# A change to a kernel

A Trainium2 kernel in raw Bass. Each change is traced through the code before it is run; then its result is given, and at the end why.

## The kernel

This version passes the check below. Parts that the changes do not touch are left out, as marked.

~~~python
from contextlib import ExitStack
import concourse.bass as bass
from concourse import mybir
F32 = mybir.dt.float32
F32R = mybir.dt.float32r
BF16 = mybir.dt.bfloat16
I32 = mybir.dt.int32
U32 = mybir.dt.uint32
ET = mybir.EngineType
ALU = mybir.AluOpType
ACT = mybir.ActivationFunctionType
AX = mybir.AxisListType
P = 128
BANK = 512
TAPS = 4
TOP_K = 2
LN_EPS = 1e-5
RMS_EPS = 1.1920929e-07
GATE_EPS = 1e-9
A_FLOOR = -200.0
LOG1P_TERMS = 8
AHEAD = 5
HALO_AT = 2
LAG = 16
COMPUTE_SEMAPHORES = (
# ... lines 26 to 36 left out
    def __init__(self, engine, semaphores):
        self.engine, self.semaphores, self.had = engine, semaphores, {}
    def wait_ge(self, name, value):
        if value > self.had.get(name, 0):
            self.had[name] = value
            self.engine.wait_ge(self.semaphores[name], value)
class BankOrder:
    def __init__(self, banks, uses):
        self.banks, self.uses = banks, uses
        self.place = {use: n for n, use in enumerate(uses)}
    def bank(self, *use):
        return self.banks[self.place[use] % len(self.banks)]
    def before(self, *use):
        n = self.place[use] - len(self.banks)
        return self.uses[n] if n >= 0 else None
def mamba_moe(nc, xT_d, x_d, w_in_d, conv_w_d, conv_b_d, norm_w_d, w_out_d, dt_bias_d, a_log_d,
              d_skip_d, router_d, rms_w_d, w1_d, w2_d, out_d):
    D = xT_d.shape[0]
    TOK = xT_d.shape[1]
    NB = 8
    NC = TOK // P
    CPB = NC // NB
    NT = NC // 4
    TPB = NT // NB
    NH = dt_bias_d.shape[1]
    DI = norm_w_d.shape[1] * P
    HD = DI // NH
    NBLK = conv_b_d.shape[1]
    NE = w1_d.shape[1] // (2 * P)
    NR = router_d.shape[1]
    HB = 2
    NSH = (NE - NR) * HB
    W = 4 * P
    W_IN = w_in_d.shape[1]
    REGION = TOK + P
    SLOT_TILES = (TOP_K * TOK + NR * (P - 1)) // P
    GROUPS = -(-SLOT_TILES // 4)
    NOWHERE = TOP_K * TOK
    ROW = D + 1
    FIRST, LAST = -AHEAD, NC + LAG + 4
    STEPS = ((0, CPB), (CPB, 2 * CPB), (2 * CPB, NC))
    DT_CHAIN = 18
    TURNS = (STEPS[0], STEPS[1], (2 * CPB, 5 * CPB), (5 * CPB, NC))
    GATE_STEPS = 13
    EARLY_EXPERTS, EARLY_ROWS, EARLY_STEPS = 20, 23, 25
    TABLE_EXPERTS, TABLE_ROWS = 27, 34
    NA, NM = 8, 12
    EARLY = (TOP_K * NA * 4 * P - NR * (P - 1)) // P // 8 * 8
    EARLY_GROUPS = EARLY // 4
    LAST_A, LAST_M = (((TOP_K * n * 4 * P + NR * (P - 1)) // P - 1) // 4 for n in (NA, NM))
    ROUTED_AT = [NC + 2, *range(NC + 3, NC + 13, 2), *range(NC + 13, LAST)]
    FILL_AT = EARLY_GROUPS - 2
    TAIL_FROM = LAST_A + 5
    TAIL_BESIDE = min(NM, GROUPS - TAIL_FROM)
    assert TAIL_FROM + NA >= LAST_M + 5
    DT_PARTS = {-3: (STEPS[1], (NC - 8, NC)), **{i - 1: ((c0, c0 + 8),) for i, c0 in enumerate(reversed(range(STEPS[2][0], NC - 8, 8)))}}
    STEPS_FROM = {-2: 1, max(DT_PARTS) + 1: 2}
    DECAYS_AT = {-2: 0, max(DT_PARTS): 1, 11: 2}
    dispatched = nc.dram_tensor("dispatched", [(NR + 1) * REGION, D + 1], F32, kind="Internal").ap()
    decay_rows = nc.dram_tensor("decay_rows", [NC * NH, P], F32, kind="Internal").ap()
    returned = nc.dram_tensor("returned", [TOP_K * TOK, D], F32, kind="Internal").ap()
    def at(i, lo, n):
        return 0 <= i - lo < n
    def due(i, n):
        t = (i - n) // 4
        return t if (i - n) % 4 == 0 and 0 <= t < NT else None
    def steps_range(c):
        return 0 if c < STEPS[0][1] else 1 if c < STEPS[1][1] else 2
    def kept_upto(c):
        return c + 1 - (c // CPB + 1)
    def shared_units(i):
        return [i - LAG] if 0 <= i - LAG < NC + 4 else []
    def conv_unit(i, ahead):
        u = i + ahead
        return u if 0 <= u < NT * NBLK else None
    def slot_tiles(gr):
        return range(4 * gr, min(4 * gr + 4, SLOT_TILES))
    def pairs_of(gr):
        return range(2 * gr, (slot_tiles(gr)[-1] // 2) + 1)
    def tiles_upto(gr, ring):
        return 4 * (gr // ring) + len(slot_tiles(gr))
    def routed_step(i):
        return ROUTED_AT.index(i) if i in ROUTED_AT else None
    GROUPS_IN_LOOP = len(ROUTED_AT) - 2
    def tail_step(gr):
        return gr - TAIL_FROM if 0 <= gr - TAIL_FROM < TAIL_BESIDE else None
    TAIL_SETS = [(t, t + 2) for t in range(0, NT - 2, 2)] + [(NT - 2, NT - 1), (NT - 1, NT)]
    def turns_of(group):
        return [n for n, (c0, c1) in enumerate(TURNS) if STEPS[group][0] <= c0 < STEPS[group][1]]
# ... lines 126 to 162 left out
    with ExitStack() as ctx:
        def sb(name, shape, dt=F32):
            return ctx.enter_context(nc.sbuf_tensor(name, shape, dt))
# ... lines 166 to 188 left out
        expert_no_t = sb("expert_no", [P, NR])
        expert_no_i = sb("expert_no_i", [P, NR], I32)
        expert_no = expert_no_t[:]
        total_a = sb("total_a", [P, NR])
        totals = sb("totals", [P, 2, NR])
        a_rate = sb("a_rate", [P, NH])
        dt = sb("dt", [P, NC, NH])
        a_log_step = sb("a_log_step", [P, NC, NH])
# ... lines 197 to 207 left out
        x_third = sb("x_third", [P, DI // P, W])
        def xbcT(t, k):
            if k < DI // P:
                return x_third[:, k] if t % 3 == 2 else xbcT_area[:, t % 3, k]
            return xbcT_area[:, t % 2, k]
# ... lines 213 to 215 left out
        mix = [sb(f"mix{i}", [P, NH, P]) for i in range(2)]
# ... lines 217 to 220 left out
        y_carried = sb("y_carried", [P, DI])
        y_inside = sb("y_inside", [P, DI])
# ... lines 223 to 233 left out
        rows = [sb(f"rows{i}", [P, TOP_K, 4, ROW]) for i in range(3)]
# ... lines 235 to 250 left out
        NHID = 2 * NSH - 1
        hid = [sb(f"hid{i}", [P, W]) for i in range(NHID)]
        dt_raw, dt_s, dt_p, dt_q = (hid[i][:, 0:NC * NH].rearrange("p (c h) -> p c h", h=NH) for i in range(4))
        banks = [ctx.enter_context(nc.psum_tensor(f"bank{i}", [P, BANK], F32)) for i in range(8)]
        act_ring, dve_ring = BankOrder(banks[0:3], act_uses), BankOrder(banks[3:6], dve_uses)
        proj_bank, down_bank = banks[6], banks[7]
        def carver(area):
            at = [0]
            def carve(n):
                at[0] += n
                return area[:, at[0] - n:at[0]]
            return carve, at
        slots_in = [sb(f"slots_in{i}", [P, 4, ROW]) for i in range(7)]
        carve, used = carver(xT[:])
# ... lines 265 to 268 left out
        AREA_UNITS = 4 * -(-used[0] // W)
        carve, _ = carver(raw[:].rearrange("p k i -> p (k i)"))
        hidden_r = [carve(W) for _ in range(4)]
        carve, _ = carver(xT[:, 12 * W:16 * W])
        picked = [[carve(W) for _ in range(TOP_K)] for _ in range(2)] + [[hid[2 * i + k][:] for k in range(TOP_K)] for i in range(3)]
        picked = [[a.rearrange("p (c d) -> p c d", c=4) for a in pair] for pair in picked]
        fill_row = sb("fill_row", [P, NR], I32)
        count_i = sb("count_i", [P, 2 * NR], I32)
        TPE, TP = EARLY // 8, -(-(SLOT_TILES - EARLY) // 8)
        tile_no = sb("tile_no", [TP, 8])
        tile_no_i = sb("tile_no_i", [TP, 8], I32)
        expert_early = sb("expert_early", [TPE, 8], I32)
        row_early = sb("row_early", [TPE, 8], I32)
        expert_late = sb("expert_late", [TP, 8], I32)
        row_late = sb("row_late", [TP, 8], I32)
        early_of, ceil_a = (sb(n, [P, NR]) for n in ("early_of", "ceil_a"))
        seg_row, seg_len = (sb(n, [P, 3, NR]) for n in ("seg_row", "seg_len"))
        carve, _ = carver(raw[:].rearrange("p k i -> p (k i)"))
        lower_a = carve(NR * NR).rearrange("p (a b) -> p a b", a=NR)
        past_a, in_a = (carve(8 * NR)[0:TPE, :].rearrange("p (n r) -> p n r", r=NR) for _ in range(2))
        rows_a, full_a, base_a, end_a, row_base_a = (carve(NR) for _ in range(5))
        t_expert_a, t_row_a = (carve(8)[0:TPE, :] for _ in range(2))
        carve, _ = carver(x_third[:].rearrange("p n i -> p (n i)"))
        lower = carve(NR * NR).rearrange("p (a b) -> p a b", a=NR)
        before = carve(3 * NR * NR).rearrange("p (s a b) -> p s a b", s=3, a=NR)
        seg_base, seg_end, seg_row0 = (carve(3 * NR).rearrange("p (s r) -> p s r", s=3) for _ in range(3))
        seg_sum = carve(3)
        in_any, t_segment, t_wrap, t_row = (carve(8)[0:TP, :] for _ in range(4))
        carve, _ = carver(mix[0][:].rearrange("p h i -> p (h i)"))
        is_past = carve(24 * NR)[0:TP, :].rearrange("p (n r) -> p n r", r=3 * NR)
        rows_all, tiles_all = (carve(2 * NR).rearrange("p (s r) -> p s r", s=2) for _ in range(2))
        carve, _ = carver(mix[1][:].rearrange("p h i -> p (h i)"))
        is_in = carve(24 * NR)[0:TP, :].rearrange("p (n r) -> p n r", r=3 * NR)
        span = CPB * P
        small_params = (
            ("dt_bias", dt_bias[:], dt_bias_d), ("a_log", a_log[:], a_log_d), ("d_skip", d_skip[:], d_skip_d),
# ... lines 305 to 313 left out
        S = {n: ctx.enter_context(nc.semaphore(n)) for n in (*COMPUTE_SEMAPHORES, *dma_semaphores)}
        block = ctx.enter_context(nc.Block())
        N_CONSTS = 20
# ... lines 317 to 321 left out
        def released(use):
            kind, n = use
            return {
                "sums": ("chunk_decays", n + 1), "turn": ("rows_copied", n + 1), "z": ("z_silu", n + 1),
                "xb": ("bt", n + 1), "xbc": ("xbc_raw", 2 * n + 2), "gT": ("gT_copied", n + 1), "hidden": ("hidden_silu", n + 1),
                "xnT": ("xnT_copied", n + 1), "routed": ("routed_silu", n + 1),
                "router": ("logits", n + 1), "rank": ("rows_taken", 6 * n + 2), "out": ("y_sum", kept_upto(n)) if n % CPB else ("gated", n + 1),
                "slotsT": ("slots_turned", n + 1), "down": ("routed_out", n + 1),
                "gram": ("state", n - 1) if n >= 2 else ("mix", n + 1),
            }[kind]
        def regs_of(engine, table, n, width, hi):
            _, vals = nc.values_load_multi_w_load_instructions(
                table[n // 8:n // 8 + 1, 0:width], engines=(engine,), min_val=0, max_val=hi,
                skip_runtime_bounds_check_because="worked out from counts")
            return vals
        def experts_of(on, engine, gr):
            if gr < EARLY_GROUPS:
                on.wait_ge("early_table", EARLY_EXPERTS)
                return regs_of(engine, expert_early, 4 * gr, 8, NR - 1)
            on.wait_ge("table", TABLE_EXPERTS)
            return regs_of(engine, expert_late, 4 * gr - EARLY, 8, NR - 1)
        def xbc_free(on, t, k):
            t -= 3 if k < DI // P else 2
            if t >= 0:
                on.wait_ge("y_out" if k != 2 else "gram", 4 * t + 4)
                if k < 3:
                    on.wait_ge("token_major", 4 * t + 4)
        @block.sync
        def sync_program(e):
# ... lines 351 to 358 left out
            on.wait_ge("consts", N_CONSTS)
            e.dma_start(dispatched[NR * REGION:NR * REGION + P, :], filler[:]).then_inc(S["filler_region"], 16)
            def rows_out(n):
                c0, c1 = TURNS[n]
                on.wait_ge("rows_copied", n + 1)
                e.dma_start(decay_rows[c0 * NH:c1 * NH, :], decay_turned[0:(c1 - c0) * NH, n, :]).then_inc(S["decay_rows"], 16)
# ... lines 365 to 375 left out
            def pick(m):
                b = m % len(picked)
                on.wait_ge("routed_added", 5 * (m - len(picked) + 1))
                for k in range(TOP_K):
                    src = returned[k * TOK + m * W:k * TOK + (m + 1) * W, :].rearrange("(c p) d -> p c d", p=P)
                    e.dma_start(picked[b][k], src).then_inc(S[f"picked{b}"], 16)
            def store(u):
                on.wait_ge("x2", 4 * (u + 1))
                e.dma_start(out_d[:, 4 * u:4 * u + 4, :], x[:, 4 * u:4 * u + 4, :]).then_inc(S["stored"], 16)
            def all_returned(upto_group):
                for b in range(len(slots_out)):
                    on.wait_ge(f"returned{b}", 16 * sum(len(slot_tiles(gr)) for gr in range(b, upto_group, len(slots_out))))
            picks_beside = min(NM, GROUPS - len(slots_in) - LAST_A)
            assert LAST_A + NA >= LAST_M
            on.wait_ge("dispatched0", NA // 2 * 8 * 16)
            on.wait_ge("dispatched1", NA // 2 * 8 * 16)
            on.wait_ge("early_table", EARLY_ROWS)
            for gr in range(GROUPS):
                if gr == 1:
                    on.wait_ge("mix", NC)
                    e.dma_start(w1_routed, w1_v[:, 0:NR]).then_inc(S["w1r_loaded"], 16)
                if gr == 2:
                    on.wait_ge("y_out", NC)
                    e.dma_start(w2_routed, w2_d[:, 0:NR * HB * D].rearrange("p (e f) -> p e f", e=NR)).then_inc(S["w2r_loaded"], 16)
                if gr == FILL_AT:
                    on.wait_ge("filler_region", 16)
                    on.wait_ge("table", 1)
                    ends = regs_of(ET.SP, fill_row, 0, NR, NR * REGION)
                    zeros = dispatched[NR * REGION:NR * REGION + P, :].rearrange("(a b) w -> a (b w)", a=16)
                    for n in range(NR):
                        e.dma_start(dispatched[bass.ds(ends[n], P), :].rearrange("(a b) w -> a (b w)", a=16), zeros).then_inc(S["filled"], 16)
                if gr == EARLY_GROUPS:
                    on.wait_ge("dispatched1", (NT // 2) * 8 * 16)
                    on.wait_ge("dispatched0", (NT // 2) * 8 * 16)
                    on.wait_ge("filled", 16 * NR)
                    on.wait_ge("table", TABLE_ROWS)
                b = gr % len(slots_in)
                if gr >= len(slots_in):
# ... lines 414 to 420 left out
                if 0 <= m < picks_beside:
                    if m == 0:
                        on.wait_ge("down", NC)
                        all_returned(LAST_A + 1)
                    if m == NA:
                        all_returned(LAST_M + 1)
                    pick(m)
            stored = 0
            for m in range(picks_beside, NT):
                if m == NM:
                    all_returned(GROUPS)
                pick(m)
                store(stored)
                stored += 1
# ... lines 435 to 439 left out
        def pool_program(e):
            on = Once(e, S)
            def const(made):
                made.then_inc(S["consts"])
            const(e.memset(ones[:], 1.0))
            const(e.memset(neg_half[:], -0.5))
# ... lines 446 to 463 left out
            const(e.tensor_copy(ident_heads[:], ident[:].unsqueeze(1).to_broadcast([P, NH, P])))
            def power(dst, src, mul, add, signal, made):
                e.tensor_scalar(dst, src, mul, add, ALU.mult, ALU.add).then_inc(S[signal])
                on.wait_ge(signal, made + 1)
                e.tensor_tensor(dst, dst, neg_half[:, 0:src.shape[1]], ALU.pow).then_inc(S[signal])
            def halos(t, k, taps):
                on.wait_ge("conv", taps)
                two = slice(k, k + 2)
                if t % TPB == 0:
                    e.memset(raw[:, two, 0:TAPS - 1], 0.0).then_inc(S["halo"])
                else:
                    e.tensor_copy(raw[:, two, 0:TAPS - 1], raw[:, two, W:W + TAPS - 1]).then_inc(S["halo"])
            def scale_x(c):
                h = c % 2
                on.wait_ge("xdt", NH * c + NH)
                on.wait_ge("chunk_decays", 3 * steps_range(c) + 3)
                on.wait_ge("state_add", c - 1)
                e.tensor_tensor(xend[h][:].rearrange("p (n s e) -> p n s e", s=2, e=HD), xdt[c % len(xdt)][:].rearrange("p n (s e) -> p n s e", e=HD)[:, :, 0:3:2, :],
                                outof[:, c, :].rearrange("p (n s) -> p n s", s=2).unsqueeze(3).to_broadcast([P, DI // P, 2, HD]), ALU.mult).then_inc(S["xend"])
            def return_rows(gr):
                b, sb_ = gr % len(slots_out), gr % len(slots_in)
                on.wait_ge("routed_out", gr + 1)
                on.wait_ge(f"slots_in{sb_}", 16 * tiles_upto(gr, len(slots_in)))
                for n in range(len(slot_tiles(gr))):
                    e.indirect_dma_start(returned, bass.IndirectOffsetOnAxis(ap=slots_in[sb_][:, n, D:ROW].bitcast(U32), axis=0),
                                         slots_out[b][:, n * P:(n + 1) * P], None, bounds_check=NOWHERE - 1,
                                         oob_is_err=False).then_inc(S[f"returned{b}"], 16)
            def last_scales(s):
                for n, (t0, t1) in enumerate(TAIL_SETS):
                    if t1 == s + 1:
                        on.wait_ge("ln_stats", 8 * (NT + s) + 8)
                        on.wait_ge("shift", NT)
                        of = rstd[:, t0:t1, 0, :]
                        e.tensor_scalar(of, mv[:, 4 * t0:4 * t1, 1].rearrange("p (t c) -> p t c", c=4), 1.0, LN_EPS, ALU.mult, ALU.add).then_inc(S["rstd"])
                        on.wait_ge("rstd", 3 * NT + 2 * n + 1)
                        e.tensor_tensor(of, of, neg_half[:, 0:4 * (t1 - t0)].rearrange("p (t c) -> p t c", c=4), ALU.pow).then_inc(S["rstd"])
# ... lines 500 to 557 left out
            def act_bank(*use):
                if (was := act_ring.before(*use)) is not None:
                    on.wait_ge(*released(was))
                return act_ring.bank(*use)
            def dve_bank(*use):
                if (was := dve_ring.before(*use)) is not None:
                    on.wait_ge(*released(was))
                    if was[0] == "gram" and was[1] < NC:
                        on.wait_ge("mix", was[1] + 1)
                return dve_ring.bank(*use)
            def dt_raws(c0, c1):
                on.wait_ge("w_in_loaded", 16)
                on.wait_ge("dt_raw_added", 1 if c1 == NC else steps_range(c0))
                for c in reversed(range(c0, c1)):
                    on.wait_ge(f"xT{c // CPB}_loaded", 16)
                    e.matmul(down_bank[:, c * NH:c * NH + P], xT[:, c * P:(c + 1) * P], w_in[:, W_IN - P:], start=True, stop=True).then_inc(S["dt_raw"])
# ... lines 574 to 586 left out
            def turn_slots(gr):
                b = gr % len(slots_in)
                on.wait_ge(f"slots_in{b}", 16 * tiles_upto(gr, len(slots_in)))
                bank = dve_bank("slotsT", gr)
                for n in range(len(slot_tiles(gr))):
                    tr = e.transpose(bank[:, n * P:(n + 1) * P], slots_in[b][:, n, 0:D], ident[:])
                tr.then_inc(S["slotsT"])
            def routed_hidden(n2):
                bank = act_bank("routed", n2)
                for n in range(2 * n2, min(2 * n2 + 2, SLOT_TILES)):
                    gr, b = n // 4, n % len(w1_now)
                    on.wait_ge("w1_picked", n + 1)
                    on.wait_ge("slots_turned", gr + 1)
                    for k in range(HB):
                        off = (n % 2 * HB + k) * P
                        mm = e.matmul(bank[:, off:off + P], w1_now[b][:, k * P:(k + 1) * P], slotsT[gr % len(slotsT)][:, n % 4 * P:(n % 4 + 1) * P], start=True, stop=True)
                mm.then_inc(S["routed_hidden"])
# ... lines 604 to 753 left out
            def dt_exp(group):
                c0, c1 = STEPS[group]
                on.wait_ge("dt_step", DT_CHAIN * group + 1)
                e.activation(dt_s[:, c0:c1, :], dt_q[:, c0:c1, :], ACT.Exp).then_inc(S["dt_exp"])
# ... lines 758 to 770 left out
            def normalise(t, signal):
                for c in range(4):
                    e.activation(x[:, 4 * t + c, :], x[:, 4 * t + c, :], ACT.Identity, scale=rstd[:, t, 0, c:c + 1], bias=shift[:, t, 0, c:c + 1]).then_inc(S[signal])
            def routed_silu(gr):
                on.wait_ge("early_table", EARLY_STEPS)
                for n2 in pairs_of(gr):
                    on.wait_ge("routed_hidden", n2 + 1)
                    was = n2 - len(hidden_r)
                    if was >= 0:
                        on.wait_ge("routed_down", was // 2 + 1)
                    cols = slice(0, min(2, SLOT_TILES - 2 * n2) * HB * P)
                    e.activation(hidden_r[n2 % len(hidden_r)][:, cols], act_ring.bank("routed", n2)[:, cols], ACT.Silu).then_inc(S["routed_silu"])
            def by_token(s):
                scaled = (s,) if s < NM else (NM, NM + 1) if s == NM else (s + 1,)
                for m in scaled:
                    if m < NT:
                        b = m % len(picked)
                        on.wait_ge(f"picked{b}", 32 * (m // len(picked) + 1))
                        on.wait_ge("gate", GATE_STEPS)
                        for c in range(4):
                            e.activation(picked[b][1][:, c, :], picked[b][1][:, c, :], ACT.Copy, scale=pick_v[:, 4 * m + c, 1:2]).then_inc(S["second_scaled"])
                if 0 <= s - 2 < NT:
                    on.wait_ge("shift", NT + s - 1)
                    normalise(s - 2, "x2")
# ... lines 795 to 882 left out
        def vector_program(e):
# ... lines 884 to 942 left out
            def ln_stats(t, n):
                for c in range(4 * t, 4 * t + 4):
                    e.bn_stats(bn[:, c, :], x[:, c, :]).then_inc(S["ln_stats"])
                    yield
                for j, c in enumerate(range(4 * t, 4 * t + 4)):
                    on.wait_ge("ln_stats", 8 * n + j + 1)
                    e.bn_aggr(mv[:, c, :], bn[:, c, :]).then_inc(S["ln_stats"])
                    yield
            def ln_shift(t, norms, made):
                on.wait_ge("rstd", made)
                mean = mv[:, 4 * t:4 * t + 4, 0].unsqueeze(1).to_broadcast([P, norms, 4])
                e.scalar_tensor_tensor(shift[:, t, 0:norms], mean, -1.0, rstd[:, t, 0:norms], ALU.mult, ALU.mult).then_inc(S["shift"])
            def conv_taps(u):
                t, k = divmod(u, NBLK)
                r, o = raw[:, k], xbcT(t, k)
                on.wait_ge("xbc_raw", 2 * u + 2)
                on.wait_ge("halo", u // 2 + 1)
                for n in range(TAPS - 1):
                    on.wait_ge("conv", 3 * u + n if n else 0)
                    e.scalar_tensor_tensor(o, r[:, n:n + W], conv_w[:, k, TAPS - 1 - n:TAPS - n], o, ALU.mult, ALU.add).then_inc(S["conv"])
                    yield
            def gram_then_mix(c):
                b = c % len(decay_all)
                on.wait_ge(f"decay{b}_loaded", 16 * (c // len(decay_all) + 1))
                on.wait_ge("mix", c - 1)
                e.tensor_tensor_scan(flat(running[c % 2]), flat(decay_all[b]), flat(ident_heads[:]), 0.0, ALU.mult, ALU.add).then_inc(S["running"])
                yield
                on.wait_ge("gram", c + 1)
                on.wait_ge("running", c + 1)
                on.wait_ge("y_out", c - 1)
                e.tensor_tensor(mix[c % 2][:], running[c % 2], dve_ring.bank("gram", c)[:, DI:DI + P].unsqueeze(1).to_broadcast([P, NH, P]), ALU.mult).then_inc(S["mix"])
                yield
            def next_state(c):
                bank = dve_ring.bank("gram", c + 2)
                on.wait_ge("state_add", c + 1)
                on.wait_ge("y_out", c)
                on.wait_ge("state_kept", kept_upto(c - 1) if c else 0)
                if c % CPB == 0:
                    e.tensor_copy(state[c % 2][:], bank[:, 0:DI]).then_inc(S["state"])
                else:
                    on.wait_ge("state_kept", kept_upto(c))
                    e.tensor_tensor(state[c % 2][:], bank[:, 0:DI], state_kept[:], ALU.add).then_inc(S["state"])
            def gate_y(c):
                bank = dve_ring.bank("out", c)
                on.wait_ge("y_out", c + 1)
                on.wait_ge("gated", c)
                if c % CPB:
                    on.wait_ge("chunk_decays", 3 * steps_range(c) + 3)
                    e.tensor_tensor(heads(y_carried[:]), heads(bank[:, DI:2 * DI]), per_head(into[:, c, :]), ALU.mult).then_inc(S["y_carried"])
                    yield
                    on.wait_ge("y_carried", kept_upto(c))
                    e.tensor_tensor(y_inside[:], bank[:, 0:DI], y_carried[:], ALU.add).then_inc(S["y_sum"])
                    yield
                    on.wait_ge("y_sum", kept_upto(c))
                on.wait_ge("z_silu", c + 1)
                on.wait_ge("gT", c - 1)
                on.wait_ge("g_squares", c - 1)
                e.tensor_tensor(g[c % len(g)][:], y_inside[:] if c % CPB else bank[:, 0:DI], zs[c % len(zs)][:], ALU.mult).then_inc(S["gated"])
                yield
            def choose(t):
# ... lines 1003 to 1016 left out
                on.wait_ge("hot", 3 * t)
                e.tensor_copy(top_f[:], top_i[:, :, 0:TOP_K]).then_inc(S["top"])
                yield
                on.wait_ge("top", 9 * t + 9)
                on.wait_ge("rows_taken", 6 * t)
                for k in range(TOP_K):
                    e.tensor_tensor(hot[:, k], expert_no.unsqueeze(1).to_broadcast([P, 4, NR]), top_f[:, :, k:k + 1].to_broadcast([P, 4, NR]), ALU.is_equal).then_inc(S["hot"])
                    yield
                on.wait_ge("hot", 3 * t + 2)
# ... lines 1026 to 1028 left out
            def rows_to_take(t):
                bank, n5 = dve_ring.bank("rank", t), 5 * NR
                now, then = next_row[t % 2], next_row[(t + 1) % 2]
                on.wait_ge("rank", t + 1)
                on.wait_ge("consts_cast", 2)
                on.wait_ge("rows_taken", 6 * t)
                if t in (NA, NM):
                    e.tensor_copy(total_a[:] if t == NA else totals[:, 0], now[:]).then_inc(S["early_total"])
                    yield
                e.tensor_tensor(row_of[:], bank[:, 0:4 * NR].rearrange("p (c r) -> p c r", r=NR), now[:].unsqueeze(1).to_broadcast([P, 4, NR]), ALU.add).then_inc(S["rows_taken"])
                yield
                e.tensor_tensor(then[:], bank[:, 4 * NR:n5], now[:], ALU.add).then_inc(S["rows_taken"])
                yield
                on.wait_ge("rows_taken", 6 * t + 1)
# ... lines 1043 to 1045 left out
                on.wait_ge("rows_taken", 6 * t + 4)
                e.tensor_reduce(row_f[:], row_hot[:].rearrange("p k c r -> p (k c) r"), AX.X, ALU.add).then_inc(S["rows_taken"])
                yield
                on.wait_ge("rows_taken", 6 * t + 5)
# ... lines 1050 to 1052 left out
                yield
            def tiles_in(dst, rows, n, more, step, sem, made):
                step(e.tensor_scalar(count_i[:, 0:n], rows, float(more), None, ALU.add))
                yield
                on.wait_ge(sem, made + 1)
                step(e.tensor_scalar(count_i[:, 0:n], count_i[:, 0:n], P.bit_length() - 1, None, ALU.arith_shift_right))
                yield
                on.wait_ge(sem, made + 2)
                step(e.tensor_copy(dst, count_i[:, 0:n]))
                yield
            def early_table():
                def step(made):
                    made.then_inc(S["early_table"])
                of8 = tile_no[0:TPE, :].unsqueeze(2).to_broadcast([TPE, 8, NR])
                by_tile = lambda a: a[0:TPE, :].unsqueeze(1).to_broadcast([TPE, 8, NR])
                on.wait_ge("conv", 3 * NT * NBLK)
                on.wait_ge("halo", 2 * NT)
                on.wait_ge("early_total", 1)
                step(e.scalar_tensor_tensor(rows_a, expert_no, -float(REGION), total_a[:], ALU.mult, ALU.add))
                yield
# ... lines 1073 to 1121 left out
            def tables():
                now = next_row[NT % 2]
                by_expert = expert_no.unsqueeze(1)
                def step(made):
                    made.then_inc(S["table"])
                on.wait_ge("rows_taken", 6 * NT)
                on.wait_ge("early_table", EARLY_STEPS)
                on.wait_ge("early_total", 2)
                on.wait_ge("y_out", NC)
                step(e.tensor_copy(fill_row[:], now[:]))
                step(e.tensor_copy(totals[:, 1], now[:]))
                on.wait_ge("table", 2)
                step(e.scalar_tensor_tensor(rows_all, by_expert.to_broadcast([P, 2, NR]), -float(REGION), totals[:], ALU.mult, ALU.add))
                on.wait_ge("table", 3)
                run(tiles_in(tiles_all.rearrange("p s r -> p (s r)"), rows_all.rearrange("p s r -> p (s r)"), 2 * NR, P - 1, step, "table", 3))
                step(e.tensor_tensor(lower, expert_no.unsqueeze(1).to_broadcast([P, NR, NR]), expert_no.unsqueeze(2).to_broadcast([P, NR, NR]), ALU.is_lt))
                step(e.tensor_scalar(seg_row[:, 1], ceil_a[:], float(P), None, ALU.mult))
                on.wait_ge("table", 6)
                step(e.tensor_tensor(seg_len[:, 1], tiles_all[:, 0], ceil_a[:], ALU.subtract))
                step(e.tensor_tensor(seg_len[:, 2], tiles_all[:, 1], tiles_all[:, 0], ALU.subtract))
                step(e.tensor_scalar(seg_row[:, 2], tiles_all[:, 0], float(P), None, ALU.mult))
                on.wait_ge("table", 10)
                step(e.tensor_tensor(before, lower.unsqueeze(1).to_broadcast([P, 3, NR, NR]), seg_len[:].unsqueeze(2).to_broadcast([P, 3, NR, NR]), ALU.mult))
                step(e.tensor_reduce(seg_sum, seg_len[:], AX.X, ALU.add))
                on.wait_ge("table", 11)
                step(e.scalar_tensor_tensor(seg_row[:], by_expert.to_broadcast([P, 3, NR]), float(REGION), seg_row[:], ALU.mult, ALU.add))
                on.wait_ge("table", 12)
                step(e.tensor_reduce(seg_base, before, AX.X, ALU.add))
                on.wait_ge("table", 15)
                step(e.tensor_scalar(seg_base[:, 1], seg_base[:, 1], seg_sum[:, 0:1], None, ALU.add))
                step(e.tensor_scalar(seg_base[:, 2], seg_base[:, 2], seg_sum[:, 0:1], seg_sum[:, 1:2], ALU.add, ALU.add))
                on.wait_ge("table", 17)
                step(e.tensor_tensor(seg_end, seg_base, seg_len[:], ALU.add))
                step(e.scalar_tensor_tensor(seg_row0, seg_base, -float(P), seg_row[:], ALU.mult, ALU.add))
                tn = tile_no[:].unsqueeze(2).to_broadcast([TP, 8, 3 * NR])
                by_tile = lambda a: a[0:TP].rearrange("p s r -> p (s r)").unsqueeze(1).to_broadcast([TP, 8, 3 * NR])
                on.wait_ge("table", 18)
                step(e.tensor_tensor(is_past[:], tn, by_tile(seg_end), ALU.is_ge))
                step(e.tensor_tensor(is_in[:], tn, by_tile(seg_base), ALU.is_ge))
                on.wait_ge("table", 20)
                step(e.tensor_reduce(t_segment, is_past[:], AX.X, ALU.add))
                on.wait_ge("table", 21)
                step(e.tensor_tensor(is_in[:], is_in[:], is_past[:], ALU.subtract))
                on.wait_ge("table", 22)
                step(e.tensor_scalar(t_wrap, t_segment, float(NR), -float(NR), ALU.is_ge, ALU.mult))
                step(e.tensor_scalar(t_row, t_segment, float(2 * NR), -float(NR), ALU.is_ge, ALU.mult))
                on.wait_ge("table", 25)
                step(e.tensor_tensor(t_wrap, t_wrap, t_row, ALU.add))
                on.wait_ge("table", 26)
                step(e.scalar_tensor_tensor(expert_late[:], t_segment, float(3 * NR - 1), t_wrap, ALU.min, ALU.add))
                on.wait_ge("table", 23)
                step(e.tensor_reduce(in_any, is_in[:], AX.X, ALU.add))
                on.wait_ge("table", 28)
                step(e.tensor_tensor(is_in[:], is_in[:], by_tile(seg_row0), ALU.mult))
                step(e.scalar_tensor_tensor(t_wrap, tile_no[:], float(P), in_any, ALU.mult, ALU.mult))
                on.wait_ge("table", 29)
                step(e.tensor_reduce(t_row, is_in[:], AX.X, ALU.add))
                on.wait_ge("table", 30)
                step(e.tensor_scalar(in_any, in_any, -float(NR * REGION), float(NR * REGION), ALU.mult, ALU.add))
                on.wait_ge("table", 31)
                step(e.tensor_tensor(t_row, t_row, t_wrap, ALU.add))
                on.wait_ge("table", 33)
                step(e.tensor_tensor(row_late[:], t_row, in_any, ALU.add))
            def in_turn(chains, later, steps=1):
                while chains:
                    chains = [g for g in chains if next(g, g) is not g]
                    for _ in range(steps):
                        next(later, None)
            def run(chain):
                for _ in chain:
                    pass
            def turned(gr):
                on.wait_ge("slotsT", gr + 1)
                if gr >= len(slotsT):
                    on.wait_ge("routed_hidden", 2 * (gr - len(slotsT)) + 2)
                cols = slice(0, len(slot_tiles(gr)) * P)
                e.tensor_copy(slotsT[gr % len(slotsT)][:, cols], dve_ring.bank("slotsT", gr)[:, cols]).then_inc(S["slots_turned"])
            experts = []
            def pick_w1(gr):
                if gr % 2 == 0:
                    experts[:] = experts_of(on, ET.DVE, gr)
                on.wait_ge("w1_scaled", NE)
                for n in slot_tiles(gr):
                    was = n - len(w1_now)
                    if was >= 0:
                        on.wait_ge("routed_hidden", was // 2 + 1)
                    e.tensor_copy(w1_now[n % len(w1_now)], w1_routed[:, bass.ds(experts[n % 8], 1), :].rearrange("p o f -> p (o f)")).then_inc(S["w1_picked"])
            def routed_group(gr):
                if gr + 2 < GROUPS:
                    turned(gr + 2)
                    pick_w1(gr + 2)
                on.wait_ge("routed_down", gr + 1)
                b = gr % len(slots_out)
                if gr >= len(slots_out):
                    on.wait_ge(f"returned{b}", 64 * (gr // len(slots_out)))
                cols = slice(0, len(slot_tiles(gr)) * P)
                e.tensor_copy(slots_out[b][:, cols], dve_ring.bank("down", gr)[:, cols]).then_inc(S["routed_out"])
            def gates_before():
                best = top_v[:, :, 0:1]
                e.tensor_tensor(rms_of[:], rstd[:, :, 0, :], rstd[:, :, 1, :], ALU.mult).then_inc(S["gate"])
                e.tensor_tensor(gexp[:], logits[:], best.to_broadcast([P, NC, NR]), ALU.subtract).then_inc(S["gate"])
                e.tensor_tensor(pick_v[:], top_v[:, :, 0:TOP_K], best.to_broadcast([P, NC, TOP_K]), ALU.subtract).then_inc(S["gate"])
                on.wait_ge("gate", 3)
                e.tensor_tensor(rms_of[:], rms_of[:], spread[:, :, 1, :], ALU.mult).then_inc(S["gate"])
                rms_by_chunk = rms_of[:].rearrange("p t c -> p (t c)").unsqueeze(2)
                on.wait_ge("gate", 4)
                e.tensor_tensor(gexp[:], gexp[:], rms_by_chunk.to_broadcast([P, NC, NR]), ALU.mult).then_inc(S["gate"])
                e.tensor_tensor(pick_v[:], pick_v[:], rms_by_chunk.to_broadcast([P, NC, TOP_K]), ALU.mult).then_inc(S["gate"])
            def gates_behind():
                on.wait_ge("gate_exp", 2)
                e.tensor_reduce(gsum[:], gexp[:], AX.X, ALU.add).then_inc(S["gate"])
                on.wait_ge("gate", 7)
                e.reciprocal(gsum[:], gsum[:]).then_inc(S["gate"])
                on.wait_ge("gate", 8)
                e.tensor_tensor(pick_v[:], pick_v[:], gsum[:].unsqueeze(2).to_broadcast([P, NC, TOP_K]), ALU.mult).then_inc(S["gate"])
                on.wait_ge("gate", 9)
                e.tensor_reduce(gden[:], pick_v[:], AX.X, ALU.add).then_inc(S["gate"])
# ... lines 1239 to 1341 left out
def kernel(**inputs):
# ... lines 1343 to 1350 left out
    def channels(v, n=P):
        return np.moveaxis(v.reshape(*v.shape[:-1], -1, n), -1, 0)
    def rows(v):
        return np.broadcast_to(v[None], (P, *v.shape))
# ... lines 1355 to 1375 left out
    args = [nc.dram_tensor(n + "_dram", v.shape, F32, kind="ExternalInput").ap() for n, v in arrays.items()]
    out = nc.dram_tensor("out_dram", (P, chunks, d), F32, kind="ExternalOutput").ap()
# ... lines 1378 to 1382 left out
~~~

## The check

Each version is built for the chip and then run in the instruction-level simulator with its race detector on. The run must end, and the outputs must be finite and agree with the reference within bounds. A version can fail by a data race, a semaphore race, a deadlock, NaN or inf, wrong values, a read of memory that it has not written, or a refusal by the build. The simulator fills memory that was never written with NaN and refuses most reads of bytes that still belong to an earlier tile.

## Change 1, to the kernel above

~~~diff
--- before.py
+++ after.py
@@ -79,16 +79,21 @@
     TURNS = (STEPS[0], STEPS[1], (2 * CPB, 5 * CPB), (5 * CPB, NC))
     GATE_STEPS = 13
     EARLY_EXPERTS, EARLY_ROWS, EARLY_STEPS = 20, 23, 25
-    TABLE_EXPERTS, TABLE_ROWS = 27, 34
-    NA, NM = 8, 12
+    LEVELS = (8, 12, 14)
+    NA, NM = LEVELS[0], LEVELS[-1]
+    SEGS = len(LEVELS) + 1
     EARLY = (TOP_K * NA * 4 * P - NR * (P - 1)) // P // 8 * 8
     EARLY_GROUPS = EARLY // 4
-    LAST_A, LAST_M = (((TOP_K * n * 4 * P + NR * (P - 1)) // P - 1) // 4 for n in (NA, NM))
+    LASTS = [((TOP_K * n * 4 * P + NR * (P - 1)) // P - 1) // 4 for n in LEVELS]
+    LAST_A = LASTS[0]
+    TABLE_EXPERTS = 13 + 4 * SEGS + SEGS * (SEGS - 1) // 2
+    TABLE_ROWS = TABLE_EXPERTS + 7
     ROUTED_AT = [NC + 2, *range(NC + 3, NC + 13, 2), *range(NC + 13, LAST)]
     FILL_AT = EARLY_GROUPS - 2
-    TAIL_FROM = LAST_A + 5
+    TAIL_LEAD = 3
+    TAIL_FROM = LAST_A + TAIL_LEAD
     TAIL_BESIDE = min(NM, GROUPS - TAIL_FROM)
-    assert TAIL_FROM + NA >= LAST_M + 5
+    assert all(TAIL_FROM + n >= last + TAIL_LEAD for n, last in zip(LEVELS, LASTS[1:]))
     DT_PARTS = {-3: (STEPS[1], (NC - 8, NC)), **{i - 1: ((c0, c0 + 8),) for i, c0 in enumerate(reversed(range(STEPS[2][0], NC - 8, 8)))}}
     STEPS_FROM = {-2: 1, max(DT_PARTS) + 1: 2}
     DECAYS_AT = {-2: 0, max(DT_PARTS): 1, 11: 2}
@@ -190,7 +195,7 @@
         expert_no_i = sb("expert_no_i", [P, NR], I32)
         expert_no = expert_no_t[:]
         total_a = sb("total_a", [P, NR])
-        totals = sb("totals", [P, 2, NR])
+        totals = sb("totals", [P, SEGS - 1, NR])
         a_rate = sb("a_rate", [P, NH])
         dt = sb("dt", [P, NC, NH])
         a_log_step = sb("a_log_step", [P, NC, NH])
@@ -273,7 +278,7 @@
         picked = [[carve(W) for _ in range(TOP_K)] for _ in range(2)] + [[hid[2 * i + k][:] for k in range(TOP_K)] for i in range(3)]
         picked = [[a.rearrange("p (c d) -> p c d", c=4) for a in pair] for pair in picked]
         fill_row = sb("fill_row", [P, NR], I32)
-        count_i = sb("count_i", [P, 2 * NR], I32)
+        count_i = sb("count_i", [P, (SEGS - 1) * NR], I32)
         TPE, TP = EARLY // 8, -(-(SLOT_TILES - EARLY) // 8)
         tile_no = sb("tile_no", [TP, 8])
         tile_no_i = sb("tile_no_i", [TP, 8], I32)
@@ -282,23 +287,22 @@
         expert_late = sb("expert_late", [TP, 8], I32)
         row_late = sb("row_late", [TP, 8], I32)
         early_of, ceil_a = (sb(n, [P, NR]) for n in ("early_of", "ceil_a"))
-        seg_row, seg_len = (sb(n, [P, 3, NR]) for n in ("seg_row", "seg_len"))
+        seg_row, seg_len = (sb(n, [P, SEGS, NR]) for n in ("seg_row", "seg_len"))
         carve, _ = carver(raw[:].rearrange("p k i -> p (k i)"))
         lower_a = carve(NR * NR).rearrange("p (a b) -> p a b", a=NR)
         past_a, in_a = (carve(8 * NR)[0:TPE, :].rearrange("p (n r) -> p n r", r=NR) for _ in range(2))
         rows_a, full_a, base_a, end_a, row_base_a = (carve(NR) for _ in range(5))
         t_expert_a, t_row_a = (carve(8)[0:TPE, :] for _ in range(2))
         carve, _ = carver(x_third[:].rearrange("p n i -> p (n i)"))
-        lower = carve(NR * NR).rearrange("p (a b) -> p a b", a=NR)
-        before = carve(3 * NR * NR).rearrange("p (s a b) -> p s a b", s=3, a=NR)
-        seg_base, seg_end, seg_row0 = (carve(3 * NR).rearrange("p (s r) -> p s r", s=3) for _ in range(3))
-        seg_sum = carve(3)
+        before = carve(SEGS * NR * NR).rearrange("p (s a b) -> p s a b", s=SEGS, a=NR)
+        seg_base, seg_end, seg_row0 = (carve(SEGS * NR).rearrange("p (s r) -> p s r", s=SEGS) for _ in range(3))
+        seg_sum = carve(SEGS)
         in_any, t_segment, t_wrap, t_row = (carve(8)[0:TP, :] for _ in range(4))
-        carve, _ = carver(mix[0][:].rearrange("p h i -> p (h i)"))
-        is_past = carve(24 * NR)[0:TP, :].rearrange("p (n r) -> p n r", r=3 * NR)
-        rows_all, tiles_all = (carve(2 * NR).rearrange("p (s r) -> p s r", s=2) for _ in range(2))
-        carve, _ = carver(mix[1][:].rearrange("p h i -> p (h i)"))
-        is_in = carve(24 * NR)[0:TP, :].rearrange("p (n r) -> p n r", r=3 * NR)
+        lower = y_carried[:, 0:NR * NR].rearrange("p (a b) -> p a b", a=NR)
+        carve, _ = carver(y_inside[:])
+        rows_flat, tiles_flat = (carve((SEGS - 1) * NR) for _ in range(2))
+        rows_all, tiles_all = (a.rearrange("p (s r) -> p s r", r=NR) for a in (rows_flat, tiles_flat))
+        is_past, is_in = (m[:].rearrange("p h i -> p (h i)")[0:TP, 0:8 * SEGS * NR].rearrange("p (n r) -> p n r", r=SEGS * NR) for m in mix)
         span = CPB * P
         small_params = (
             ("dt_bias", dt_bias[:], dt_bias_d), ("a_log", a_log[:], a_log_d), ("d_skip", d_skip[:], d_skip_d),
@@ -386,7 +390,7 @@
                 for b in range(len(slots_out)):
                     on.wait_ge(f"returned{b}", 16 * sum(len(slot_tiles(gr)) for gr in range(b, upto_group, len(slots_out))))
             picks_beside = min(NM, GROUPS - len(slots_in) - LAST_A)
-            assert LAST_A + NA >= LAST_M
+            assert all(LAST_A + n >= last for n, last in zip(LEVELS, LASTS[1:]))
             on.wait_ge("dispatched0", NA // 2 * 8 * 16)
             on.wait_ge("dispatched1", NA // 2 * 8 * 16)
             on.wait_ge("early_table", EARLY_ROWS)
@@ -422,13 +426,13 @@
                     if m == 0:
                         on.wait_ge("down", NC)
                         all_returned(LAST_A + 1)
-                    if m == NA:
-                        all_returned(LAST_M + 1)
+                    if m in LEVELS:
+                        all_returned(LASTS[LEVELS.index(m) + 1] + 1)
                     pick(m)
             stored = 0
             for m in range(picks_beside, NT):
-                if m == NM:
-                    all_returned(GROUPS)
+                if m in LEVELS:
+                    all_returned([*LASTS[1:], GROUPS - 1][LEVELS.index(m)] + 1)
                 pick(m)
                 store(stored)
                 stored += 1
@@ -1032,8 +1036,8 @@
                 on.wait_ge("rank", t + 1)
                 on.wait_ge("consts_cast", 2)
                 on.wait_ge("rows_taken", 6 * t)
-                if t in (NA, NM):
-                    e.tensor_copy(total_a[:] if t == NA else totals[:, 0], now[:]).then_inc(S["early_total"])
+                if t in LEVELS:
+                    e.tensor_copy(total_a[:] if t == NA else totals[:, LEVELS.index(t) - 1], now[:]).then_inc(S["early_total"])
                     yield
                 e.tensor_tensor(row_of[:], bank[:, 0:4 * NR].rearrange("p (c r) -> p c r", r=NR), now[:].unsqueeze(1).to_broadcast([P, 4, NR]), ALU.add).then_inc(S["rows_taken"])
                 yield
@@ -1122,66 +1126,82 @@
             def tables():
                 now = next_row[NT % 2]
                 by_expert = expert_no.unsqueeze(1)
-                def step(made):
-                    made.then_inc(S["table"])
+                steps = [0]
+                def step(instruction):
+                    instruction.then_inc(S["table"])
+                    steps[0] += 1
+                    return steps[0]
+                def after(n):
+                    on.wait_ge("table", n)
                 on.wait_ge("rows_taken", 6 * NT)
                 on.wait_ge("early_table", EARLY_STEPS)
-                on.wait_ge("early_total", 2)
+                on.wait_ge("early_total", len(LEVELS))
                 on.wait_ge("y_out", NC)
+                on.wait_ge("gated", NC)
                 step(e.tensor_copy(fill_row[:], now[:]))
-                step(e.tensor_copy(totals[:, 1], now[:]))
-                on.wait_ge("table", 2)
-                step(e.scalar_tensor_tensor(rows_all, by_expert.to_broadcast([P, 2, NR]), -float(REGION), totals[:], ALU.mult, ALU.add))
-                on.wait_ge("table", 3)
-                run(tiles_in(tiles_all.rearrange("p s r -> p (s r)"), rows_all.rearrange("p s r -> p (s r)"), 2 * NR, P - 1, step, "table", 3))
-                step(e.tensor_tensor(lower, expert_no.unsqueeze(1).to_broadcast([P, NR, NR]), expert_no.unsqueeze(2).to_broadcast([P, NR, NR]), ALU.is_lt))
+                last = step(e.tensor_copy(totals[:, SEGS - 2], now[:]))
+                after(last)
+                rows = step(e.scalar_tensor_tensor(rows_all, by_expert.to_broadcast([P, SEGS - 1, NR]), -float(REGION), totals[:], ALU.mult, ALU.add))
+                after(rows)
+                run(tiles_in(tiles_flat, rows_flat, (SEGS - 1) * NR, P - 1, step, "table", rows))
+                tiles = rows + 3
+                below = step(e.tensor_tensor(lower, expert_no.unsqueeze(1).to_broadcast([P, NR, NR]), expert_no.unsqueeze(2).to_broadcast([P, NR, NR]), ALU.is_lt))
                 step(e.tensor_scalar(seg_row[:, 1], ceil_a[:], float(P), None, ALU.mult))
-                on.wait_ge("table", 6)
-                step(e.tensor_tensor(seg_len[:, 1], tiles_all[:, 0], ceil_a[:], ALU.subtract))
-                step(e.tensor_tensor(seg_len[:, 2], tiles_all[:, 1], tiles_all[:, 0], ALU.subtract))
-                step(e.tensor_scalar(seg_row[:, 2], tiles_all[:, 0], float(P), None, ALU.mult))
-                on.wait_ge("table", 10)
-                step(e.tensor_tensor(before, lower.unsqueeze(1).to_broadcast([P, 3, NR, NR]), seg_len[:].unsqueeze(2).to_broadcast([P, 3, NR, NR]), ALU.mult))
-                step(e.tensor_reduce(seg_sum, seg_len[:], AX.X, ALU.add))
-                on.wait_ge("table", 11)
-                step(e.scalar_tensor_tensor(seg_row[:], by_expert.to_broadcast([P, 3, NR]), float(REGION), seg_row[:], ALU.mult, ALU.add))
-                on.wait_ge("table", 12)
-                step(e.tensor_reduce(seg_base, before, AX.X, ALU.add))
-                on.wait_ge("table", 15)
-                step(e.tensor_scalar(seg_base[:, 1], seg_base[:, 1], seg_sum[:, 0:1], None, ALU.add))
-                step(e.tensor_scalar(seg_base[:, 2], seg_base[:, 2], seg_sum[:, 0:1], seg_sum[:, 1:2], ALU.add, ALU.add))
-                on.wait_ge("table", 17)
+                after(tiles)
+                lens = step(e.tensor_tensor(seg_len[:, 1], tiles_all[:, 0], ceil_a[:], ALU.subtract))
+                for k in range(2, SEGS):
+                    lens = step(e.tensor_tensor(seg_len[:, k], tiles_all[:, k - 1], tiles_all[:, k - 2], ALU.subtract))
+                for k in range(2, SEGS):
+                    begins = step(e.tensor_scalar(seg_row[:, k], tiles_all[:, k - 2], float(P), None, ALU.mult))
+                after(lens)
+                befores = step(e.tensor_tensor(before, lower.unsqueeze(1).to_broadcast([P, SEGS, NR, NR]), seg_len[:].unsqueeze(2).to_broadcast([P, SEGS, NR, NR]), ALU.mult))
+                sums = step(e.tensor_reduce(seg_sum, seg_len[:], AX.X, ALU.add))
+                after(begins)
+                step(e.scalar_tensor_tensor(seg_row[:], by_expert.to_broadcast([P, SEGS, NR]), float(REGION), seg_row[:], ALU.mult, ALU.add))
+                after(befores)
+                bases = step(e.tensor_reduce(seg_base, before, AX.X, ALU.add))
+                for k in range(1, SEGS):
+                    after(bases)
+                    for n in range(k):
+                        bases = step(e.tensor_scalar(seg_base[:, k], seg_base[:, k], seg_sum[:, n:n + 1], None, ALU.add))
+                        if n + 1 < k:
+                            after(bases)
+                after(bases)
                 step(e.tensor_tensor(seg_end, seg_base, seg_len[:], ALU.add))
-                step(e.scalar_tensor_tensor(seg_row0, seg_base, -float(P), seg_row[:], ALU.mult, ALU.add))
-                tn = tile_no[:].unsqueeze(2).to_broadcast([TP, 8, 3 * NR])
-                by_tile = lambda a: a[0:TP].rearrange("p s r -> p (s r)").unsqueeze(1).to_broadcast([TP, 8, 3 * NR])
-                on.wait_ge("table", 18)
-                step(e.tensor_tensor(is_past[:], tn, by_tile(seg_end), ALU.is_ge))
-                step(e.tensor_tensor(is_in[:], tn, by_tile(seg_base), ALU.is_ge))
-                on.wait_ge("table", 20)
-                step(e.tensor_reduce(t_segment, is_past[:], AX.X, ALU.add))
-                on.wait_ge("table", 21)
-                step(e.tensor_tensor(is_in[:], is_in[:], is_past[:], ALU.subtract))
-                on.wait_ge("table", 22)
-                step(e.tensor_scalar(t_wrap, t_segment, float(NR), -float(NR), ALU.is_ge, ALU.mult))
-                step(e.tensor_scalar(t_row, t_segment, float(2 * NR), -float(NR), ALU.is_ge, ALU.mult))
-                on.wait_ge("table", 25)
-                step(e.tensor_tensor(t_wrap, t_wrap, t_row, ALU.add))
-                on.wait_ge("table", 26)
-                step(e.scalar_tensor_tensor(expert_late[:], t_segment, float(3 * NR - 1), t_wrap, ALU.min, ALU.add))
-                on.wait_ge("table", 23)
-                step(e.tensor_reduce(in_any, is_in[:], AX.X, ALU.add))
-                on.wait_ge("table", 28)
-                step(e.tensor_tensor(is_in[:], is_in[:], by_tile(seg_row0), ALU.mult))
-                step(e.scalar_tensor_tensor(t_wrap, tile_no[:], float(P), in_any, ALU.mult, ALU.mult))
-                on.wait_ge("table", 29)
-                step(e.tensor_reduce(t_row, is_in[:], AX.X, ALU.add))
-                on.wait_ge("table", 30)
+                ends = step(e.scalar_tensor_tensor(seg_row0, seg_base, -float(P), seg_row[:], ALU.mult, ALU.add))
+                tn = tile_no[:].unsqueeze(2).to_broadcast([TP, 8, SEGS * NR])
+                by_tile = lambda a: a[0:TP].rearrange("p s r -> p (s r)").unsqueeze(1).to_broadcast([TP, 8, SEGS * NR])
+                after(ends - 1)
+                past = step(e.tensor_tensor(is_past, tn, by_tile(seg_end), ALU.is_ge))
+                begun = step(e.tensor_tensor(is_in, tn, by_tile(seg_base), ALU.is_ge))
+                after(past)
+                segment = step(e.tensor_reduce(t_segment, is_past, AX.X, ALU.add))
+                after(begun)
+                inside = step(e.tensor_tensor(is_in, is_in, is_past, ALU.subtract))
+                after(segment)
+                wrap = step(e.tensor_scalar(t_wrap, t_segment, float(NR), -float(NR), ALU.is_ge, ALU.mult))
+                for k in range(2, SEGS):
+                    more = step(e.tensor_scalar(t_row, t_segment, float(k * NR), -float(NR), ALU.is_ge, ALU.mult))
+                    after(more)
+                    wrap = step(e.tensor_tensor(t_wrap, t_wrap, t_row, ALU.add))
+                after(wrap)
+                experts_made = step(e.scalar_tensor_tensor(expert_late[:], t_segment, float(SEGS * NR - 1), t_wrap, ALU.min, ALU.add))
+                assert experts_made == TABLE_EXPERTS, experts_made
+                after(inside)
+                any_in = step(e.tensor_reduce(in_any, is_in, AX.X, ALU.add))
+                after(any_in)
+                rows_in = step(e.tensor_tensor(is_in, is_in, by_tile(seg_row0), ALU.mult))
+                after(experts_made)
+                behind = step(e.scalar_tensor_tensor(t_wrap, tile_no[:], float(P), in_any, ALU.mult, ALU.mult))
+                after(rows_in)
+                row = step(e.tensor_reduce(t_row, is_in, AX.X, ALU.add))
+                after(behind)
                 step(e.tensor_scalar(in_any, in_any, -float(NR * REGION), float(NR * REGION), ALU.mult, ALU.add))
-                on.wait_ge("table", 31)
-                step(e.tensor_tensor(t_row, t_row, t_wrap, ALU.add))
-                on.wait_ge("table", 33)
-                step(e.tensor_tensor(row_late[:], t_row, in_any, ALU.add))
+                after(row)
+                added = step(e.tensor_tensor(t_row, t_row, t_wrap, ALU.add))
+                after(added)
+                rows_made = step(e.tensor_tensor(row_late[:], t_row, in_any, ALU.add))
+                assert rows_made == TABLE_ROWS, rows_made
             def in_turn(chains, later, steps=1):
                 while chains:
                     chains = [g for g in chains if next(g, g) is not g]
~~~

### Trace

1. The hunks in order.
- Constants: `LEVELS = (8, 12, 14)`, `NM` 12 to 14, `SEGS = 4`, `LASTS`, computed `TABLE_EXPERTS` and `TABLE_ROWS`, `TAIL_LEAD = 3` (was 5).
- `totals` becomes `[P, 3, NR]`, `count_i` `[P, 3*NR]`, `seg_row`/`seg_len` `[P, 4, NR]`.
- Scratch: `lower` moves to `y_carried`, `rows_flat`/`tiles_flat` to `y_inside`, `is_past`/`is_in` use `mix[0]`/`mix[1]`.
- Sync: the assert and the `all_returned` bounds go by `LEVELS`.
- `rows_to_take`: a copy at t = 8, 12, 14, counting `early_total`.
- `tables()`: a rewrite with counted steps on semaphore `table`, all VectorE.

2. Sizes. `GROUPS` and `TAIL_BESIDE` need shapes from `kernel`, whose lines are partly left out. `LEVELS[-1] = 14` implies NT above 14. With NT = 16, TOK = 8192, and NR = 14 as a trial value: `SLOT_TILES` = (16384+1778)//128 = 141, `GROUPS` = 36, `EARLY` = 48. `LASTS` = 19, 27, 31. `TAIL_FROM` = 22; 22+8 ≥ 27+3 and 22+12 ≥ 31+3 both hold exactly. The Sync assert gives 27 ≥ 27 and 31 ≥ 31. The asserts pass for these values.

3. Do the carved areas fit? For that trial, `x_third` with DI = 256 has 1024 columns. The new carve takes 4·196 = 784 for `before`, 3·56 = 168, 4 for `seg_sum`, 32 for the four t rows: 988. `lower` takes 196 of 256 columns of `y_carried`; the two flats take 84 of `y_inside`; `is_past` takes 8·56 = 448 of NH·128, 512 for four heads. A smaller NR fits too. SBUF growth is a few NR-wide rows, too small to matter.

4. Who still uses the borrowed bytes? `mix` is read by TensorE; `on.wait_ge("y_out", NC)` remains. `y_inside` is read by the product that increments `gated`; `on.wait_ge("gated", NC)` is added, and `y_carried` is read by the earlier `y_sum` step, which that product waits for. Can the new wait hang VectorE on itself? Row ranks depend on routing of gated data, and `on.wait_ge("rows_taken", 6 * NT)` stands first, so the gating has been issued. These handovers are ordered.

5. Early totals. At t = 8, `total_a` is written; at t = 12, `totals[:, 0]`; at t = 14, `totals[:, 1]`. The table writes `totals[:, 2]` itself. `on.wait_ge("early_total", len(LEVELS))` asks for 3, which three copies give. Every slice is written before `rows_all` reads it.

6. Sync returns. `picks_beside` = min(14, 36-7-19) = 10 in the trial. m = 0 waits for groups 0 to 19; m = 8 for groups up to `LASTS[1]` = 27. After the loop m = 12 takes index 1, `LASTS[2]` = 31, and m = 14 takes `GROUPS - 1`, all groups. Is a pick ever asked for before its wait can be met? Tail step s runs beside group 22+s: s = 8 beside 30 needs 27, s = 12 beside 34 needs 31. The distance is three or more. The first picks and the ring wait `5 * (m - len(picked) + 1)` look back five picks. In `by_token`, s < 14 scales s, s = 14 scales 14 and 15, s = 15 asks for 16 and is skipped. The printed lines give no cycle; the remainder of `routed_group` and the PE order are left out.

7. Step counts in `tables()`. fill 1, last 2, rows 3, tiles 4–6, below 7, `seg_row[:, 1]` 8, lens 9–11, begins 12–13, befores 14, sums 15, `seg_row` 16, `seg_base` 17, base additions 18, 19–20, 21–23, `seg_end` 24, `seg_row0` 25, past 26, begun 27, segment 28, inside 29, wrap 30. Then k = 2: more 31, wrap 32; k = 3: more 33, wrap 34; experts 35. The formula is 13+16+6 = 35. any_in 36, rows_in 37, behind 38, row 39, `in_any` 40, added 41, rows 42 = 35+7. Both asserts hold.

8. True dependences, first half. `before` reads `lower` (7) and `seg_len` (11) after 11. `seg_row` waits for 13. `seg_base` waits for 14. The additions read `seg_sum` (15) after 17, and each repeated addition into one slice waits for the one before: 19 then 20, 21, 22, 23. `seg_end` waits for 23. `is_past` waits for 24, `is_in` follows in order and reads `seg_base`; t_segment waits for 26. All closed.

9. Values. The base of segment k adds the sums of segments 0 to k-1. The expert is the segment count capped at 4·NR-1, minus NR for each threshold NR, 2NR, 3NR reached. That gives 0 to NR-1. The arithmetic is right.

10. The wrap loop by hand, for buffer reuse. After `after(segment)`, step 30 writes `t_wrap`, 31 writes `t_row`, `after(more)` waits for 31, and step 32 is `step(e.tensor_tensor(t_wrap, t_wrap, t_row, ALU.add))`, reading `t_row`. The loop returns to k = 3: step 33, `more = step(e.tensor_scalar(t_row, t_segment, float(k * NR), ...))`, overwrites `t_row`. Which wait lies between 32 and 33? None: the last one was for 31, and the next, `after(more)`, comes behind the write. With three segments the loop would have run once, so the fourth makes the reuse.

11. Does VectorE itself order that read with that write? The Trainium skill's VectorE page describes the DRAIN as a start-to-start gap and not a data-visibility fence, and measures an unguarded same-engine read-after-write going stale. It does not state that a write after a read is safe, though the pipeline would make harm unlikely. Both accesses cover the same 8 columns of partitions 0 to TP-1.

12. How does the code treat other write-after-read pairs on VectorE? The old `on.wait_ge("table", 30)` before rewriting `in_any` had only that purpose: step 28 had long been waited for and step 30 merely read `in_any`. `gram_then_mix` waits `mix` c-1 before rewriting `running`, and `choose` waits `hot` 3t before rewriting `top_f`. The rewrite keeps `after(behind)` before `in_any` and `after(experts_made)` before `t_wrap`. The pair 32/33 is the exception, unordered by any semaphore.

13. The rest. `t_row` at 39 is behind 37, so behind the read at 34. `t_wrap` at 34 reads 32's result after 33, in order. `is_in` at 37 waits for 36. Operands are all SBUF on VectorE, and no new PSUM access appears.

14. Weighing. Counts, spans, values and waits between engines hold. The unordered rewrite of `t_row` occurs on every schedule, since the loop is static, and a detector that demands completion order between accesses meets it there. The values would likely still come out right. The forecast is a data race on `t_row`, with the doubt resting on whether same-engine write-after-read pairs are counted.

Verdict before the run: it fails with a data race (chance of passing: 30 in 100).

### Result

The version failed with a data race.

~~~text
RaceCondition: Single-core race (core 0)
WRITE(x_third) without proper synchronization with prior op READ(x_third) which is DVE instruction #1262, but this WRITE is only synchronized with DVE instructions through #1261.
Prior Instruction I-13924 : DVE TensorTensor wait:S[table]>=31 out=[dt.float32@x_third_set+972:[[1024, 12], [1, 8]]] in=[dt.float32@x_third_set+972:[[1024, 12], [1, 8]], dt.float32@x_third_set+980:[[1024, 12], [1, 8]]] op=AluOpType.add  update:S[table]++1
Current Instruction I-13925 : DVE TensorScalarPtr out=[dt.float32@x_third_set+980:[[1024, 12], [1, 8]]] in=[dt.float32@x_third_set+964:[[1024, 12], [1, 8]], 42, -14] op0=AluOpType.is_ge reverse0=False op1=AluOpType.mult reverse1=False apply_transpose=False is_tensor_scalar_addr=False is_scalar_tensor_tensor=False is_tensor_tensor_scan=False negate_second_output=False  update:S[table]++1
~~~

## Trying a fix

Step 10 found it: I-13925 (step 33) overwrites `t_row` at x_third+980 while #1262, I-13924 (step 32), may still read it, because the last wait is 31. The wait for 32 must precede 33, so `after(wrap)` belongs inside the loop; other printed reuses in `tables()` have waits.

~~~diff
--- before.py
+++ after.py
@@ -1185,5 +1185,5 @@
                     after(more)
                     wrap = step(e.tensor_tensor(t_wrap, t_wrap, t_row, ALU.add))
-                after(wrap)
+                    after(wrap)
                 experts_made = step(e.scalar_tensor_tensor(expert_late[:], t_segment, float(SEGS * NR - 1), t_wrap, ALU.min, ALU.add))
                 assert experts_made == TABLE_EXPERTS, experts_made
~~~

Each pass now waits for its own addition, so step 33 follows the completed read of step 32, and step 35 still waits for 34. No increment is added, so 35 and 42 stay. The wait is on earlier VectorE work and cannot deadlock. What remains is a fault the first one hid, likely in the tail with `TAIL_LEAD = 3` and `NM` at 14, whose engine order is partly left out. A pass is more likely than not. Chance of passing: 82 in 100.

The patched version passed the check.

The pass confirms that the missing wait was the one fault this check still met, and that 35 and 42 still hold. The patched version was not run on a chip. The patch cures the fault and adds just the order of step 33 after step 32. A second carved tile for `t_row` would also do: 988 plus 8 columns fit in 1024. The forecast's tail fault, partly a guess at left-out lines, did not appear.

## Why change 1 failed

The rule comes from the message: the checker asks for synchronization, a wait or an explicit drain, before a VectorE write over bytes that an earlier VectorE instruction reads. Before the change `t_row` was filled and added into `t_wrap` once, and its later rewrite by `tensor_reduce` came behind waits that counted that addition. The harm of the unguarded pair on a chip is unclear.

The trace in hindsight. The forecast of a data race on `t_row` was right, and steps 10 and 12 decided it. Steps 2 and 3 used trial values with NR = 14; the message's immediates and its 12 partitions agree with them, and the carve total of 988 fits its offsets. Step 4's argument that VectorE had already issued the gating, and step 6's pacing, leaned on left-out code; the patched version's pass bears both out for this check. The doubt in step 14, whether same-engine write-after-read pairs are counted, is settled for the checker: they are. The result does not settle that pair on a chip. The trace named no second fault, and none appeared.

To carry over. When a straight sequence with one scratch tile is turned into a loop over more segments, check that the second trip's overwrite waits for the first trip's last reader of that tile, even on the same VectorE queue.
